# Start-up of the attention stage in column halves with separate PSUM banks for the first pair, and an earlier gating step on ScalarE in the expert stage

A Trainium2 kernel in raw Bass, reviewed for correctness before it was run.

## The reference

~~~python
import numpy as np
import jax
import jax.numpy as jnp
def _softmax(x, axis=-1):
    return jax.nn.softmax(x, axis=axis)
def _gelu(x):
    return jax.nn.gelu(x, approximate=True)
def _silu(x):
    return jax.nn.silu(x)
def _sigmoid(x):
    return jax.nn.sigmoid(x)
def _layernorm(x, axis=-1, eps=1e-05):
    m = jnp.mean(x, axis=axis, keepdims=True)
    v = jnp.var(x, axis=axis, keepdims=True)
    return (x - m) / jnp.sqrt(v + eps)
def _scatter_add(tgt, idx, src, axis=0):
    return tgt.at[idx].add(src)
def _segment_sum(src, seg, n):
    return jax.ops.segment_sum(src, seg, n)
kernel_name = 'mk_seq_postln_d1_jaxref_r4_9e87a6'
def setup_inputs(seed: int=0):
    np.random.seed(seed)
    _w = jnp.asarray
    def _L0_attn_setup():
        import jax, jax.numpy as jnp
        import numpy as np
        B, T, C = (64, 64, 256)
        N_HEAD, HEAD_SIZE, KV_RANK = (16, 64, 128)
        BLOCK_SIZE = 64
        key = jax.random.key(seed)
        ks = jax.random.split(key, 5)
        HD = N_HEAD * HEAD_SIZE
        def init(k, shape):
            fan_in = shape[0]
            bound = 1.0 / np.sqrt(fan_in)
            return jax.random.uniform(k, shape, jnp.float32, -bound, bound)
        return {'x': jax.random.normal(ks[0], (B, T, C), jnp.float32), 'w_kv_down': init(ks[1], (C, KV_RANK)), 'w_kv_up': init(ks[2], (KV_RANK, 2 * HD)), 'w_q': init(ks[3], (C, HD)), 'w_out': init(ks[4], (HD, C))}
    _L0_attn_in = _L0_attn_setup()
    def _L0_ffn_setup():
        import jax, jax.numpy as jnp
        import numpy as np
        DIM = 256
        NUM_EXPERTS = 8
        HIDDEN = 1024
        CAP_FACTOR = 2.0
        B, S = (4, 512)
        key = jax.random.key(seed)
        ks = jax.random.split(key, 6)
        scale_r = 1.0 / np.sqrt(DIM)
        scale_1 = 1.0 / np.sqrt(DIM)
        scale_2 = 1.0 / np.sqrt(HIDDEN)
        return {'x': jax.random.normal(ks[0], (B, S, DIM), dtype=jnp.float32), 'router_w': jax.random.uniform(ks[1], (NUM_EXPERTS, DIM), jnp.float32, -scale_r, scale_r), 'w1': jax.random.uniform(ks[2], (NUM_EXPERTS, DIM, HIDDEN), jnp.float32, -scale_1, scale_1), 'b1': jax.random.uniform(ks[3], (NUM_EXPERTS, HIDDEN), jnp.float32, -scale_1, scale_1), 'w2': jax.random.uniform(ks[4], (NUM_EXPERTS, HIDDEN, DIM), jnp.float32, -scale_2, scale_2), 'b2': jax.random.uniform(ks[5], (NUM_EXPERTS, DIM), jnp.float32, -scale_2, scale_2)}
    _L0_ffn_in = _L0_ffn_setup()
    _d = {'L0_attn_x': _L0_attn_in['x'], 'L0_attn_w_kv_down': _L0_attn_in['w_kv_down'], 'L0_attn_w_kv_up': _L0_attn_in['w_kv_up'], 'L0_attn_w_q': _L0_attn_in['w_q'], 'L0_attn_w_out': _L0_attn_in['w_out'], 'L0_ffn_router_w': _L0_ffn_in['router_w'], 'L0_ffn_w1': _L0_ffn_in['w1'], 'L0_ffn_b1': _L0_ffn_in['b1'], 'L0_ffn_w2': _L0_ffn_in['w2'], 'L0_ffn_b2': _L0_ffn_in['b2']}
    _x0 = _d['L0_attn_x']
    _d['L0_attn_x'] = jax.random.normal(jax.random.fold_in(jax.random.key(seed), 1), (8, 1024, 256), dtype=_x0.dtype)
    del _x0
    return _d
def reference(L0_attn_x, L0_attn_w_kv_down, L0_attn_w_kv_up, L0_attn_w_q, L0_attn_w_out, L0_ffn_router_w, L0_ffn_w1, L0_ffn_b1, L0_ffn_w2, L0_ffn_b2):
    def _L0_attn_ref(x, w_kv_down, w_kv_up, w_q, w_out):
        import jax, jax.numpy as jnp
        import numpy as np
        B, T, C = (64, 64, 256)
        N_HEAD, HEAD_SIZE, KV_RANK = (16, 64, 128)
        BLOCK_SIZE = 64
        Bx, Tx, Cx = x.shape
        HD = N_HEAD * HEAD_SIZE
        latent_kv = x @ w_kv_down
        kv = latent_kv @ w_kv_up
        k, v = (kv[..., :HD], kv[..., HD:])
        k = k.reshape(Bx, Tx, N_HEAD, HEAD_SIZE)
        v = v.reshape(Bx, Tx, N_HEAD, HEAD_SIZE)
        q = (x @ w_q).reshape(Bx, Tx, N_HEAD, HEAD_SIZE)
        scale = HEAD_SIZE ** (-0.5)
        att = jnp.einsum('bqhd,bkhd->bhqk', q, k) * scale
        causal = jnp.tril(jnp.ones((Tx, Tx), dtype=bool))
        att = jnp.where(causal, att, -jnp.inf)
        att = jax.nn.softmax(att, axis=-1)
        y = jnp.einsum('bhqk,bkhd->bqhd', att, v)
        y = y.reshape(Bx, Tx, HD)
        return y @ w_out
    def _L0_ffn_ref(x, router_w, w1, b1, w2, b2):
        import jax, jax.numpy as jnp
        import numpy as np
        DIM = 256
        NUM_EXPERTS = 8
        HIDDEN = 1024
        CAP_FACTOR = 2.0
        B, S = (4, 512)
        Bz, Sz, Dz = x.shape
        E = router_w.shape[0]
        capacity = max(1, int(Sz * CAP_FACTOR / E) + 1)
        scores = jax.nn.softmax(jnp.einsum('bsd,ed->bse', x, router_w), axis=-1)
        scores_t = jnp.swapaxes(scores, 1, 2)
        gate_vals, sel_idx = jax.lax.top_k(scores_t, capacity)
        b_idx = jnp.arange(Bz)[:, None, None]
        tokens = x[b_idx, sel_idx]
        h = jnp.einsum('becd,edh->bech', tokens, w1) + b1[None, :, None, :]
        h = jax.nn.gelu(h, approximate=False)
        y = jnp.einsum('bech,ehd->becd', h, w2) + b2[None, :, None, :]
        gated = y * gate_vals[..., None]
        out = jnp.zeros_like(x).at[b_idx, sel_idx].add(gated)
        return out
    x = L0_attn_x
    x = _layernorm(x + _L0_attn_ref(x, L0_attn_w_kv_down, L0_attn_w_kv_up, L0_attn_w_q, L0_attn_w_out), axis=-1)
    x = _layernorm(x + _L0_ffn_ref(x, L0_ffn_router_w, L0_ffn_w1, L0_ffn_b1, L0_ffn_w2, L0_ffn_b2), axis=-1)
    return x
_drawn_inputs = setup_inputs
def setup_inputs(seed=0):
    import zlib
    import numpy as np
    out = dict(_drawn_inputs(seed))
    spreads = {}
    factors = {'L0_attn_w_kv_down': 3.317,
     'L0_attn_w_kv_up': 3.225,
     'L0_attn_w_q': 8.0,
     'L0_attn_w_out': 3.342,
     'L0_ffn_b1': 8.0,
     'L0_ffn_b2': 8.0}
    for name, (base, spread) in spreads.items():
        noise = np.random.default_rng([zlib.crc32(name.encode()), seed]).standard_normal(out[name].shape)
        drawn = base * np.exp(spread * noise) if base else spread * noise
        out[name] = jnp.asarray(drawn.astype(out[name].dtype))
    for name, factor in factors.items():
        out[name] = (out[name] * factor).astype(out[name].dtype)
    return out
~~~

## The kernel before

This version passed the check below.

Parts that the change does not touch are left out, as marked.

~~~python
from contextlib import ExitStack
from dataclasses import dataclass
import numpy as np
import concourse.bass as bass
from concourse import mybir
F32 = mybir.dt.float32
F32R = mybir.dt.float32r
BF16 = mybir.dt.bfloat16
I32 = mybir.dt.int32
U32 = mybir.dt.uint32
ALU = mybir.AluOpType
ACT = mybir.ActivationFunctionType
AX = mybir.AxisListType
P = 128
B, T, C = 8, 1024, 256
NTOK = B * T
NH, HS, RANK = 16, 64, 128
HD = NH * HS
NPAIR = NH // 2
SCALE = HS ** -0.5
NE, HID = 8, 1024
CAP = int(T * 2.0 / NE) + 1
FULL = CAP // P
LEFT = FULL * P
ROUNDS = -(-CAP // 8)
EPS = 1e-5
KC = C // P
MASKED = -1e37
HALF = 512
QT = T // P
BH = B * NE
NA = 3
class Bridge:
    def __init__(self, sb, sem, xt):
        self.xt = xt
        self.xt_hi = sb("b_xt_hi", [P, KC, T], F32R)
# ... lines 37 to 47 left out
def attention_stage(nc, x_t, w_down, w_q, w_k, w_v, y_d, w_out, R):
    NPAIRS = B * NPAIR
    CH = 24
    Q_AT, K_AT, V_AT = (12, 15), (2, 5), (7, 9)
    with ExitStack() as ctx:
        sb = lambda n, s, d=F32: ctx.enter_context(nc.sbuf_tensor(n, s, d))
        pb = lambda n, s, d=F32: ctx.enter_context(nc.psum_tensor(n, s, d))
        sem = lambda n: ctx.enter_context(nc.semaphore(n))
# ... lines 56 to 101 left out
        def chunks(s):
            g, q, _ = step(s)
            return [((s if g == 0 else 8 + 2 * (s - 8)) + c, 4 * c, min(4, q + 1 - 4 * c)) for c in range(g + 1)]
        def halves(c):
            return slice(c * HALF, (c + 1) * HALF)
        def turned_in(s, k):
            return s_ps[k % 2][:, HALF:T] if s == 14 else t_ps[k % 2][:]
        def over_pairs(eng, first, slots):
            first()
            for n in range(NPAIRS):
                after = min(2, NPAIRS - 1 - n)
                for g in range(2):
                    slots(n, n % NPAIR, g, after)
        X_SPLIT = [(NPAIR - 2, s) for s in (0, 2, 4, 6)]
        L_AT = (10, 14)
        W_SPLIT = 4
        def x_piece(i):
            return i // 2, halves(i % 2)
        def placed(eng, n, i):
            if not (isinstance(n, int) and n == 0):
                if i == 0:
                    eng.wait_ge(q_placed, 64 * n)
                if i == 2:
                    eng.wait_ge(k_placed, 96 * n)
        def latents(n, m, s):
            return L_AT.index(s) if m == NPAIR - 2 and s in L_AT and not last_batch(n) else None
        def bank(n, c):
            return o_ps if c and isinstance(n, int) and n == 0 else j_ps
        WO_SPLIT = (0, 2, 4, 6)
        def wo_piece(w, i):
            return w[:, 2 * i:2 * i + 2, :]
        def last_batch(n):
            return isinstance(n, int) and n >= NPAIRS - NPAIR
        @block.gpsimd
        def _(pool):
            for free in (*pv_done, y_copied, *y_out):
                pool.sem_inc(free, 1)
            pool.memset(ident[:], 0.0).then_inc(const_ready, 1)
            pool.wait_ge(const_ready, 1)
            pool.affine_select(out=ident[:], in_=ident[:], compare_op=ALU.not_equal, fill=1.0, base=0,
                               pattern=[[-1, P]], channel_multiplier=1).then_inc(const_ready, 1)
            pool.wait_ge(const_ready, 2)
            pool.memset(mask[:], 0.0).then_inc(const_ready, 1)
            pool.wait_ge(const_ready, 3)
            pool.affine_select(out=mask[:, T - P:T], in_=mask[:, T - P:T], compare_op=ALU.is_ge, fill=-MASKED, base=0,
                               pattern=[[-1, P]], channel_multiplier=1).then_inc(const_ready, 1)
            for u in range(2):
                for h in range(2):
                    pool.memset(k_lz[u][h][:].bitcast(F32), 0.0).then_inc(const_ready, 1)
            def norm(n, s):
                q = step(s % 16)[1]
# ... lines 153 to 156 left out
            def weights_low(n, u):
                pool.wait_ge(w_high, n + 1)
                pool.sem_inc(passed, 1)
                pool.tensor_tensor(wqk_lo[u][:], wqk[u][:], wqk_hi[u][:].bitcast(F32), ALU.subtract).then_inc(w_low, 1)
            def first():
                weights_low(0, 0)
                weights_low(1, 1)
# ... lines 164 to 174 left out
        def _(sp):
            xt_v = x_t.rearrange("(k p) (b t) -> p k b t", p=P, t=T)
            def load_weights(m, u):
# ... lines 178 to 180 left out
                sp.dma_start(wv[u][:], w_v[:, bass.ds(m * P, P)]).then_inc(w_in[u], 16)
            def load_x(b):
                sp.dma_start(xt[:], xt_v[:, :, bass.ds(b, 1), :].rearrange("p k o t -> p k (o t)")).then_inc(x_in, 16)
            def store_y(b, m, g):
                sp.wait_ge(y_copied, 2 * (NPAIR * b + m) + g + 2)
                sp.sem_inc(passed, 1)
                sp.dma_start(y_d[bass.ds(2 * b + g, 1), :, bass.ds(m, 1), :].rearrange("o p m c -> p (o m c)"),
                             y[g][:]).then_inc(y_out[g], 16)
            def place_queries(n, u):
                sp.wait_ge(low_done, 4 * n + 2)
                sp.sem_inc(passed, 1)
                for h in range(2):
                    own, other = slice(64 * h, 64 * h + 64), slice(64 - 64 * h, 128 - 64 * h)
                    sp.dma_start(q_hl[u][h][own, :].bitcast(F32), q_high[own, :].bitcast(F32)).then_inc(q_placed, 16)
                    sp.dma_start(q_hl[u][h][other, :].bitcast(F32), q_low[own, :].bitcast(F32)).then_inc(q_placed, 16)
            def place_keys(n, u):
                sp.wait_ge(low_done, 4 * n + 4)
                sp.sem_inc(passed, 1)
                for h in range(2):
                    own, other = slice(64 * h, 64 * h + 64), slice(64 - 64 * h, 128 - 64 * h)
                    for rows in (own, other):
                        sp.dma_start(k_hh[u][h][rows, :].bitcast(F32), k_high[own, :].bitcast(F32)).then_inc(k_placed, 16)
                    sp.dma_start(k_lz[u][h][own, :].bitcast(F32), k_low[own, :].bitcast(F32)).then_inc(k_placed, 16)
            def turn(b, m, u, weights=True, keys=True, reload=True):
                n = NPAIR * b + m
                if reload and m_is(m, NPAIR - 4):
                    sp.wait_ge(x_low, 4 * b + 4)
                    sp.sem_inc(passed, 1)
                    load_x(b + 1)
                if weights:
                    sp.wait_ge(proj_done, 6 * n + 12)
                    sp.sem_inc(passed, 1)
                    load_weights((m + 3) & (NPAIR - 1), 1 - u)
# ... lines 214 to 216 left out
                if keys:
                    place_keys(n + 2, u)
                store_y(b, m, 1)
            def m_is(m, value):
                return isinstance(m, int) and m == value
            sp.dma_start(wd[:], w_down.rearrange("(k p) r -> p k r", p=P)).then_inc(wd_in, 16)
            load_x(0)
            load_weights(0, 0)
            load_weights(1, 1)
            sp.wait_ge(const_ready, 8)
            place_queries(0, 0)
            place_keys(0, 0)
            sp.wait_ge(proj_done, 6)
            load_weights(2, 0)
            place_queries(1, 1)
            place_keys(1, 1)
            with sp.Fori(0, B - 1) as b:
                with sp.Fori(0, 2) as j:
                    for u in range(2):
                        turn(b, 2 * j + u, u)
                for m in range(4, NPAIR):
                    turn(b, m, m % 2)
            sp.wait_ge(x_low, 4 * B)
            sp.dma_start(R.wo, w_out.rearrange("(m p) c -> p m c", p=P)).then_inc(R.wo_in, 16)
            for m in range(NPAIR):
                if m == NPAIR - 1:
                    sp.wait_ge(scores_done, 16 * (NPAIRS - 1))
                    sp.wait_ge(y_out[0], 16 * NPAIR + 1)
                    for c, part in enumerate(R.yt):
                        sp.dma_start(part, y_d[0][:, 2 * c:2 * c + 2, :]).then_inc(R.yt_in, 16)
                turn(B - 1, m, m % 2, weights=m + 3 < NPAIR, keys=m + 2 < NPAIR, reload=False)
        @block.tensor
        def _(pe):
            def scores(n, u, s):
# ... lines 251 to 253 left out
                for c in range(g + 1):
# ... lines 255 to 257 left out
                    mm = pe.matmul(out, q_hl[u][h][:, cols], k_lz[u][h][:, w], start=False, stop=True)
                mm.then_inc(scores_done, 1)
            def turn(n, s):
                pe.wait_ge(norm_done, 16 * n + s + 1)
                if s == 14:
                    pe.wait_ge(exp_done, 16 * n + 16)
                for k, first, count in chunks(s):
# ... lines 265 to 268 left out
                    for j in range(count):
                        mm = pe.transpose(turned_in(s, k)[:, j * P:(j + 1) * P],
                                          prob[s % 4][:, (first + j) * P:(first + j + 1) * P], ident[:])
                    mm.then_inc(turned, 1)
            def pv(n, u, g, tiles):
                if 0 in tiles:
# ... lines 275 to 283 left out
                                       prob_t[g][:, h, k, off:HALF], start=(k == 0), stop=(k == 4 * g + 3),
                                       skip_group_check=True)
                if 4 * g + 3 in tiles:
                    mm.then_inc(pv_done[g], 1)
            def project_l(b, c):
                first = isinstance(b, int) and b == 0
                if c == 0:
                    pe.wait_ge(x_low, 4 * b + 4)
                if first:
                    pe.wait_ge(wd_low, 1)
                elif c == 0:
                    pe.wait_ge(v_copied, 2 * NPAIR * b)
                else:
                    pe.wait_ge(low_done, 4 * NPAIR * b + 1)
                out = bank(b, c)
                for k in range(KC):
                    pe.matmul(out[:], wd_hi[:, k, :], xt_hi[:, k, halves(c)], start=(k == 0), stop=False)
                    pe.matmul(out[:], wd_hi[:, k, :], xt_lo[:, k, halves(c)], start=False, stop=False)
                    mm = pe.matmul(out[:], wd_lo[:, k, :], xt_hi[:, k, halves(c)], start=False, stop=(k == KC - 1))
                mm.then_inc(lat_done, 1)
            def latents_copied(b, c):
                pe.wait_ge(l_copied, 2 * b + c + 1)
            def project_q(n, u, c, fresh=False):
                first = isinstance(n, int) and n == 0
                if c == 0:
                    pe.wait_ge(w_low, n + 1)
                    pe.wait_ge(x_low, 4 * (n >> 3) + 4)
                if first:
                    latents_copied(0, c)
                elif fresh:
                    latents_copied(n >> 3, c)
                elif c == 0:
                    pe.wait_ge(v_copied, 2 * n)
                else:
                    pe.wait_ge(low_done, 4 * n + 1)
                out = bank(n, c)
                for k in range(KC):
                    pe.matmul(out[:], wqk_hi[u][:, k, :], xt_hi[:, k, halves(c)], start=(k == 0), stop=False)
                    pe.matmul(out[:], wqk_hi[u][:, k, :], xt_lo[:, k, halves(c)], start=False, stop=False)
                    mm = pe.matmul(out[:], wqk_lo[u][:, k, :], xt_hi[:, k, halves(c)], start=False, stop=(k == KC - 1))
                mm.then_inc(proj_done, 1)
            def project_k(n, u, c):
                if c == 0:
                    pe.wait_ge(l_low, 2 * (n >> 3) + 2)
                pe.wait_ge(low_done, 4 * n + (1 if isinstance(n, int) and n == 0 else 2) + c)
                out = bank(n, c)
                pe.matmul(out[:], wqk_hi[u][:, KC, :], lat_hi[:, halves(c)], start=True, stop=False)
                pe.matmul(out[:], wqk_hi[u][:, KC, :], lat_lo[:, halves(c)], start=False, stop=False)
                pe.matmul(out[:], wqk_lo[u][:, KC, :], lat_hi[:, halves(c)], start=False, stop=True
                          ).then_inc(proj_done, 1)
            def project_v(n, u, c):
                first = isinstance(n, int) and n == 0
                if c == 0:
                    pe.wait_ge(w_in[u], 48 * (n >> 1) + 48)
                    pe.wait_ge(l_copied, 2 * (n >> 3) + 2)
                if first:
                    pe.wait_ge(low_done, 3 + c)
                elif c == 0:
                    pe.wait_ge(low_done, 4 * n + 4)
                else:
                    pe.wait_ge(v_copied, 2 * n + 1)
                for j in range(4):
                    k = 4 * c + j
                    mm = pe.matmul(bank(n, c)[:, j * P:(j + 1) * P], lat[:, k * P:(k + 1) * P], wv[u][:],
                                   start=True, stop=True)
                mm.then_inc(proj_done, 1)
            def keys_ready(n):
                pe.wait_ge(q_placed, 64 * n + 64)
                pe.wait_ge(k_placed, 96 * n + 96)
            def first():
                pe.wait_ge(const_ready, 8)
                for c in range(2):
                    project_l(0, c)
                for c in range(2):
                    project_q(0, 0, c)
                for c in range(2):
                    project_k(0, 0, c)
                for c in range(2):
                    project_v(0, 0, c)
                keys_ready(0)
                scores(0, 0, 0)
                scores(0, 0, 1)
                pe.wait_ge(exp_done, 1)
                scores(0, 0, 2)
                for c in range(2):
                    project_q(1, 1, c)
            values_0 = {14: [0, 1, 2, 3]}
            values_1 = {1: [0, 1, 2, 3], 4: [4, 5, 6, 7]}
            def slots(n, m, g, after):
                u = m % 2
                first = isinstance(n, int) and n == 0
                for s in range(8 * g, 8 * g + 8):
                    if s + 3 < 16:
                        pe.wait_ge(exp_done, 16 * n + s + 2)
                        scores(n, u, s + 3)
                    elif after:
                        if s == 13:
                            keys_ready(n + 1)
                        pe.wait_ge(exp_done, 16 * n + s + 2)
                        scores(n + 1, 1 - u, s + 3 - 16)
# ... lines 384 to 400 left out
        def _(act):
            def exp(n, s):
                q = step(s % 16)[1]
                act.wait_ge(max_done, 16 * n + s + 1)
                act.activation(prob[s % 4][:, 0:(q + 1) * P], s_ps[s % 2][:, 0:(q + 1) * P], ACT.Exp, scale=-1.0,
                               bias=neg_max[:, s % 4:s % 4 + 1],
                               accum_out=total[:, s % 4:s % 4 + 1]).then_inc(exp_done, 1)
            def high(n, u, i):
                act.wait_ge(proj_done, 6 * n + i + 1)
                placed(act, n, i)
                act.activation((q_high if i < 2 else k_high)[:, halves(i % 2)], bank(n, i % 2)[:], ACT.Copy,
                               scale=-SCALE if i < 2 else 1.0).then_inc(high_done, 1)
            def copy_v(n, u, c):
                act.wait_ge(proj_done, 6 * n + 5 + c)
                act.activation(v[u][:, 4 * c:4 * c + 4, :], bank(n, c)[:].rearrange("p (j c) -> p j c", c=P),
                               ACT.Copy).then_inc(v_copied, 1)
            def weights_high(n, u):
                act.wait_ge(w_in[u], 48 * (n >> 1) + 48)
                if not (isinstance(n, int) and n < 2):
                    act.wait_ge(proj_done, 6 * n - 8)
                act.activation(wqk_hi[u][:], wqk[u][:], ACT.Copy).then_inc(w_high, 1)
            def x_split(b, i):
                k, cols = x_piece(i)
                if i == 0:
                    act.wait_ge(x_in, 16 * b + 16)
                    if not (isinstance(b, int) and b == 0):
                        act.wait_ge(proj_done, 6 * NPAIR * b - 4)
                act.activation(xt_hi[:, k, cols], xt[:, k, cols], ACT.Copy).then_inc(x_high, 1)
            def l_split(b, i):
                act.wait_ge(lat_done, 2 * b + i + 1)
                if not (isinstance(b, int) and b == 0):
                    act.wait_ge(proj_done, 6 * NPAIR * b)
                act.activation(lat[:, halves(i)], bank(b, i)[:], ACT.Copy).then_inc(l_copied, 1)
                act.wait_ge(l_copied, 2 * b + i + 1)
                act.activation(lat_hi[:, halves(i)], lat[:, halves(i)], ACT.Copy).then_inc(l_high, 1)
            def wo_high(i):
                if i == 0:
                    act.wait_ge(R.wo_in, 16)
                    act.wait_ge(proj_done, 6 * NPAIRS - 4)
                act.activation(wo_piece(R.wo_hi, i), wo_piece(R.wo, i), ACT.Copy).then_inc(R.wo_high, 1)
            def first():
                act.wait_ge(wd_in, 16)
                act.activation(wd_hi[:], wd[:], ACT.Copy).then_inc(wd_high, 1)
                for i in range(4):
                    x_split(0, i)
                weights_high(0, 0)
                for i in range(2):
                    l_split(0, i)
                weights_high(1, 1)
                for i in range(4):
                    high(0, 0, i)
                for c in range(2):
                    copy_v(0, 0, c)
                exp(0, 0)
                exp(0, 1)
                high(1, 1, 0)
            def slots(n, m, g, after):
                u = m % 2
                for s in range(8 * g, 8 * g + 8):
# ... lines 460 to 476 left out
                    for k, b0, count in chunks(s):
                        if k % 2 == 0:
                            act.wait_ge(turned, CH * n + k + 1)
                            act.wait_ge(pv_done[g], n + 1)
                            act.activation(prob_t[g][:, h, b0:b0 + count, q % 4 * P:(q % 4 + 1) * P],
                                           turned_in(s, k)[:, 0:count * P].rearrange("p (j c) -> p j c", c=P),
                                           ACT.Copy).then_inc(copied[0], 1)
                    if s - 1 in Q_AT and after >= 2:
                        high(n + 2, u, Q_AT.index(s - 1))
            over_pairs(act, first, slots)
        @block.vector
        def _(dve):
# ... lines 489 to 493 left out
                dve.tensor_tensor_reduce(part, part, mask[:, T - (q + 1) * P:T], 1.0, -MASKED, ALU.add, ALU.min,
                                         neg_max[:, s % 4:s % 4 + 1]).then_inc(max_done, 1)
            def invert(n, s):
                dve.wait_ge(exp_done, 16 * n + s + 1)
                dve.reciprocal(inv[:, s % 4:s % 4 + 1], total[:, s % 4:s % 4 + 1]).then_inc(inv_done, 1)
            def low(n, u, i):
                dve.wait_ge(high_done, 4 * n + i + 1)
                placed(dve, n, i)
                cols = halves(i % 2)
                if i < 2:
                    ins = dve.scalar_tensor_tensor(out=q_low[:, cols], in0=bank(n, i % 2)[:], scalar=-SCALE,
                                                   in1=q_high[:, cols].bitcast(F32), op0=ALU.mult, op1=ALU.subtract)
                else:
                    ins = dve.tensor_tensor(k_low[:, cols], bank(n, i % 2)[:], k_high[:, cols].bitcast(F32), ALU.subtract)
                ins.then_inc(low_done, 1)
            def copy_y(n, g):
                dve.wait_ge(pv_done[g], n + 2)
                dve.wait_ge(y_out[g], 16 * n + 1)
                dve.tensor_copy(y[g][:], o_ps[:]).then_inc(y_copied, 1)
            def x_split(b, i):
                k, cols = x_piece(i)
                dve.wait_ge(x_high, 4 * b + i + 1)
                dve.tensor_tensor(xt_lo[:, k, cols], xt[:, k, cols], xt_hi[:, k, cols].bitcast(F32), ALU.subtract
                                  ).then_inc(x_low, 1)
            def l_split(b, i):
                dve.wait_ge(l_high, 2 * b + i + 1)
                dve.tensor_tensor(lat_lo[:, halves(i)], lat[:, halves(i)], lat_hi[:, halves(i)].bitcast(F32),
                                  ALU.subtract).then_inc(l_low, 1)
            def wo_low(i):
                dve.wait_ge(R.wo_high, i + 1)
                dve.tensor_tensor(wo_piece(R.wo_lo, i), wo_piece(R.wo, i), wo_piece(R.wo_hi, i).bitcast(F32),
                                  ALU.subtract).then_inc(R.wo_low, 1)
            def first():
                dve.wait_ge(wd_high, 1)
                dve.tensor_tensor(wd_lo[:], wd[:], wd_hi[:].bitcast(F32), ALU.subtract).then_inc(wd_low, 1)
                for i in range(4):
                    x_split(0, i)
                for i in range(2):
                    l_split(0, i)
                for i in range(4):
                    low(0, 0, i)
                maximum(0, 0)
                maximum(0, 1)
                invert(0, 0)
                maximum(0, 2)
                invert(0, 1)
# ... lines 540 to 601 left out
def turn_lists(pe, K, ident, first_ps, second_ps):
    pe.wait_ge(K.maxed, ROUNDS)
    pe.wait_ge(K.kept, 1)
    for kind, rows in enumerate((K.inds, K.vals)):
        for f in range(FULL):
            mm = pe.transpose(second_ps[:, kind, f * BH:(f + 1) * BH], rows[BH:P, (FULL - 1 - f) * P:(FULL - f) * P],
                              ident[BH:P, BH:P])
    mm.then_inc(K.second_turned, 1)
    for kind, rows in enumerate((K.inds, K.vals)):
        for f in range(FULL):
            mm = pe.transpose(first_ps[:, kind, f * BH:(f + 1) * BH], rows[0:BH, 1 + f * P:1 + (f + 1) * P],
                              ident[0:BH, 0:BH])
    mm.then_inc(K.first_turned, 1)
def copy_second(act, K, second_ps):
    act.wait_ge(K.second_turned, 1)
    act.activation(K.second[:], second_ps, ACT.Copy).then_inc(K.second_copied, 1)
def copy_first(dve, K, first_ps):
    dve.wait_ge(K.first_turned, 1)
    dve.tensor_copy(K.first[:], first_ps).then_inc(K.first_copied, 1)
def flip_second(pe, K, flip, flip_ps):
    pe.wait_ge(K.second_copied, 1)
    pe.matmul(flip_ps, flip[:], K.second[:], start=True, stop=True).then_inc(K.flipped, 1)
def merge_lists(dve, K, flip_ps):
    dve.wait_ge(K.first_copied, 1)
    dve.wait_ge(K.flipped, 1)
    dve.tensor_tensor(K.keep[:], K.first[:, 1, :], flip_ps[:, 1, :], ALU.is_ge).then_inc(K.merge_step, 1)
    dve.tensor_tensor(K.step[:], K.first[:, 0, :], flip_ps[:, 0, :], ALU.subtract).then_inc(K.merge_step, 1)
    dve.wait_ge(K.merge_step, 2)
    dve.tensor_tensor(K.step[:], K.step[:], K.keep[:], ALU.mult).then_inc(K.merge_step, 1)
# ... lines 631 to 633 left out
    dve.tensor_tensor(K.idx[:].rearrange("p f b e -> p (f b e)"), K.step[:], flip_ps[:, 0, :],
                      ALU.add).then_inc(K.merged, 1)
def two_lists(bank):
    return bank[:, 0:2 * FULL * BH].rearrange("p (k f) -> p k f", k=2)
def output_stage(nc, x, router_t, w1, y_d, x1_d, acc_d, R, L):
    G = NTOK // HALF
    UNITS = all_units()
    MQ = 2
    NQ = NPAIR // MQ
    SCORE_AT = 2 * NA
    ROUNDS_AT = [0 if n <= SCORE_AT else 4 for n in range(G)]
    STARTS = [min(ROUNDS, sum(ROUNDS_AT[:n])) for n in range(G)] + [ROUNDS]
    with ExitStack() as ctx:
        sb = lambda n, s, d=F32: ctx.enter_context(nc.sbuf_tensor(n, s, d))
        pb = lambda n, s, d=F32: ctx.enter_context(nc.psum_tensor(n, s, d))
        sem = lambda n: ctx.enter_context(nc.semaphore(n))
# ... lines 650 to 669 left out
        K = Choice(sb, sem, "ca_", sb("ca_score", [P, HALF])[:], L.idx[0], L.gate[0])
# ... lines 671 to 689 left out
        def low_parts(n):
            return range(NQ) if n < 2 else range(1)
        def values_ready(eng, n):
            eng.wait_ge(y_low, sum(len(low_parts(i)) for i in range(n + 1)))
            if n >= 2:
                eng.wait_ge(y_low_p, (NQ - 1) * (n - 1))
        @block.sync
        def _(sp):
            def load_y(n):
                for c in range(NQ):
                    sp.dma_start(yt[n % 2][c], y_d[n][:, c * MQ:(c + 1) * MQ, :]).then_inc(y_in[n % 2], 16)
            def load_x(n):
                sp.dma_start(xin[n % 2][:], rows(x, n)).then_inc(xx_in[n % 2], 16)
            load_y(1)
            sp.dma_start(rw[:], router_t.rearrange("(k p) e -> p k e", p=P)).then_inc(rw_in, 16)
            for n in range(2):
                load_x(n)
            for g in range(2):
                sp.wait_ge(R.y_out[g], 16 * B * NPAIR + 1)
            for n in range(2, G):
                values_ready(sp, n - 2)
# ... lines 711 to 717 left out
        def _(pool):
            pool.memset(ident[:], 0.0).then_inc(const_ready, 1)
            pool.memset(expo[:], -0.5).then_inc(const_ready, 1)
            pool.memset(L.flip[:], 0.0).then_inc(const_ready, 1)
            pool.wait_ge(const_ready, 3)
            pool.affine_select(out=ident[:], in_=ident[:], compare_op=ALU.not_equal, fill=1.0, base=0,
                               pattern=[[-1, P]], channel_multiplier=1).then_inc(const_ready, 1)
            pool.affine_select(out=L.flip[:], in_=L.flip[:], compare_op=ALU.not_equal, fill=1.0, base=1 - P,
                               pattern=[[1, P]], channel_multiplier=1).then_inc(const_ready, 1)
# ... lines 727 to 999 left out
def expert_stage(nc, w1, b1, w2, b2, L, x1_d, acc_d, out):
    NV = 2 * NE
    UNITS = all_units()
    LAST = len(UNITS) - 1
    HC = HID // P
    HB = 4
    RB = 4
    PS = 4
    PER = 3
    TURN_AT = -(-ROUNDS // PER)
    FB = 8
    NF = NA * NE
    EARLY = list(range(2 * NA))
    with ExitStack() as ctx:
        sb = lambda n, s, d=F32: ctx.enter_context(nc.sbuf_tensor(n, s, d))
        pb = lambda n, s, d=F32: ctx.enter_context(nc.psum_tensor(n, s, d))
        sem = lambda n: ctx.enter_context(nc.semaphore("e_" + n))
# ... lines 1017 to 1037 left out
        K = Choice(sb, lambda n: ctx.enter_context(nc.semaphore(n)), "cb_", L.score, L.idx[1], L.gate[1])
# ... lines 1039 to 1098 left out
        LATE = [2 * b + h for b in range(NA, B) for h in range(2)]
        GROUPS = EARLY + LATE
        END = units_of(NV - 1)[0].i
# ... lines 1102 to 1166 left out
        def _(pool):
# ... lines 1168 to 1191 left out
            def weights_low(n, c):
                whole, high, low = quarter(n, c)
                pool.wait_ge(w_high, 4 * n + c + 1)
                pool.tensor_tensor(low, whole, high.bitcast(F32), ALU.subtract).then_inc(w_low, 1)
            def spread(k):
                v = k % FB
# ... lines 1198 to 1218 left out
            def fix_scatter():
# ... lines 1220 to 1223 left out
                pool.indirect_dma_start(out=out, out_offset=bass.IndirectOffsetOnAxis(ap=left[0:NF, 0:1], axis=0),
                                        in_=fix[:], in_offset=None, bounds_check=NTOK - 1).then_inc(fix_out, 16)
            pool.memset(expo[:], -0.5).then_inc(const_ready, 1)
            pool.wait_ge(const_ready, 1)
            for c in (2, 3):
                weights_low(0, c)
# ... lines 1230 to 1251 left out
        def _(pe):
            def turn(x):
# ... lines 1254 to 1261 left out
                for k in range(KC):
                    for q in range(len(x.tiles)):
                        rows = x.rows(q)
                        mm = pe.transpose(t_ps[k][:, q * P:q * P + rows], tok[v][0:rows, q, k * P:(k + 1) * P],
                                          ident[0:rows, 0:rows])
                    mm.then_inc(turned, 1)
            def hidden(x):
                N, u = x.width(), x.n % 2
# ... lines 1270 to 1275 left out
                for m in range(HC):
                    pe.wait_ge(gelu_done, HC * x.i + m + 1)
                    out = h_ps[m % HB][:, 0:N]
                    for k in range(KC):
# ... lines 1280 to 1282 left out
                        mm = pe.matmul(out, w1_lo[u][:, w], tok_hi[:, k, 0:N], start=False, stop=(k == KC - 1))
                    mm.then_inc(h_done, 1)
            def outputs(x):
                u = x.n % 2
# ... lines 1287 to 1289 left out
                for q in range(len(x.tiles)):
# ... lines 1291 to 1293 left out
                    for m in range(HC):
# ... lines 1295 to 1299 left out
                        mm = pe.matmul(out, hid_lo[:, m, cols], w2_hi[u][:, w], start=False, stop=(m == HC - 1))
                    mm.then_inc(y_done, 1)
                    if q == 1 and x.i in (TURN_AT, TURN_AT + 1):
                        pe.wait_ge(t_low, 2 * x.i + 4)
# ... lines 1304 to 1314 left out
        def _(act):
            def weights_high(n, c):
# ... lines 1317 to 1319 left out
                if c == 2:
                    act.wait_ge(w2_in, 16 * n + 16)
                act.activation(high, whole, ACT.Copy).then_inc(w_high, 1)
            def tokens_high(x):
                N = x.width()
                for k in range(KC):
                    act.wait_ge(turned, 2 * x.i + k + 1)
                    act.activation(tok_hi[:, k, 0:N], t_ps[k][:, 0:N], ACT.Copy).then_inc(t_high, 1)
            def gated(x):
                for q in range(len(x.tiles)):
                    rows = x.rows(q)
# ... lines 1331 to 1346 left out
            for x in UNITS:
                N = x.width()
# ... lines 1349 to 1354 left out
                    act.activation(raw[m % RB][:, 0:N], h_ps[m % HB][:, 0:N], ACT.Gelu, bias=b1s[x.n % 2][:, m:m + 1]
                                   ).then_inc(gelu_done, 1)
                if x.i < LAST:
                    tokens_high(UNITS[x.i + 1])
                if x.i == TURN_AT:
                    keep_places(act, K, L.base)
                for k in early_group(x, 2) + ended(x.i - 2):
                    close(k)
                for c in quarters(x):
                    if step_of(x) == 0:
                        act.wait_ge(g_done, x.before + 1)
                    weights_high(x.n + 1, c)
                gated(x)
                if x.i == TURN_AT:
                    copy_second(act, K, two_lists(t_ps[0]))
            for k in ended(LAST - 1):
                close(k)
        @block.vector
        def _(dve):
            def tokens_low(x):
                N = x.width()
                for k in range(KC):
                    dve.wait_ge(t_high, 2 * x.i + k + 1)
                    dve.tensor_tensor(tok_lo[:, k, 0:N], t_ps[k][:, 0:N], tok_hi[:, k, 0:N].bitcast(F32),
                                      ALU.subtract).then_inc(t_low, 1)
            def hidden_low(x, m):
                N = x.width()
                dve.wait_ge(h_high, HC * x.i + m + 1)
                dve.tensor_tensor(hid_lo[:, m, 0:N], raw[m % RB][:, 0:N], hid_hi[:, m, 0:N].bitcast(F32),
                                  ALU.subtract).then_inc(h_low, 1)
            def measure(k):
                v = k % FB
# ... lines 1387 to 1389 left out
                for j in range(4):
                    dve.wait_ge(f_stat, 4 * k + j + 1)
                    dve.sem_inc(passed, 1)
                    ins = dve.bn_aggr(mv[v][:, j, :], stats[v][:, j, :])
                ins.then_inc(f_mv, 1)
            def close(k):
                v = k % FB
                dve.wait_ge(f_rstd, k + 1)
                for j in range(4):
                    ins = dve.tensor_scalar(fin[v][:, j, :], fin[v][:, j, :], mv[v][:, j, 0:1], rstd[v][:, j:j + 1],
                                            ALU.subtract, ALU.mult)
                ins.then_inc(f_closed_last, 1)
            def choose_left():
                last = slice(CAP - 1, CAP)
# ... lines 1404 to 1407 left out
                dve.tensor_tensor(keep_left[:], K.vals[0:BH, 0:1], far[:, 1:2], ALU.is_ge).then_inc(left_step, 1)
                dve.tensor_tensor(step_left[:], K.inds[0:BH, 0:1], far[:, 0:1], ALU.subtract).then_inc(left_step, 1)
                dve.wait_ge(left_step, 2)
                dve.tensor_tensor(step_left[:], step_left[:], keep_left[:], ALU.mult).then_inc(left_step, 1)
# ... lines 1412 to 1423 left out
            for c in range(2):
                whole, high, low = quarter(0, c)
                dve.wait_ge(w_high, c + 1)
                dve.tensor_tensor(low, whole, high.bitcast(F32), ALU.subtract).then_inc(w_low_first, 1)
            tokens_low(UNITS[0])
            for x in UNITS:
# ... lines 1430 to 1468 left out
def post_ln_attention_moe(nc, x, x_t, w_down, w_k, w_v, w_q, w_out, router_t, w1, b1, w2, b2, out):
    y_d = nc.dram_tensor("y_d", (2 * B, P, NPAIR, HALF), F32).ap()
    x1_d = nc.dram_tensor("x1_d", (NTOK, C), F32).ap()
    acc_d = nc.dram_tensor("acc_d", (NTOK, C), F32).ap()
    with ExitStack() as ctx:
        sb = lambda n, s, d=F32: ctx.enter_context(nc.sbuf_tensor(n, s, d))
        sem = lambda n: ctx.enter_context(nc.semaphore(n))
        L = Lists(sb, sem)
        with ExitStack() as both:
            R = Bridge(lambda n, s, d=F32: both.enter_context(nc.sbuf_tensor(n, s, d)), sem, L.xt)
# ... lines 1479 to 1481 left out
def kernel(**inputs):
# ... lines 1483 to 1503 left out
    for name, value in laid.items():
        arrays[name] = np.ascontiguousarray(value)
        args.append(nc.dram_tensor(name, arrays[name].shape, mybir.dt.from_np(arrays[name].dtype),
                                   kind="ExternalInput").ap())
    out = nc.dram_tensor("out", (NTOK, C), F32, kind="ExternalOutput").ap()
# ... lines 1509 to 1512 left out
~~~

## The change

The change shortens the fill of the attention pipeline. Batch 0 of x arrives in two column halves, and the first pair's query and key projections go to idle PSUM banks (`t_ps` and the upper halves of `s_ps`), so they no longer wait for each other's evacuation. Projections, high/low splits and placement DMAs of that pair run half by half, so the first eight score steps start once half 0 is placed; `keys_ready(0)` gates step 8. In the expert stage ScalarE runs `gated(x)` before the closing and weight-splitting work.

~~~diff
--- before.py
+++ after.py
@@ -114,20 +114,28 @@
                     slots(n, n % NPAIR, g, after)
         X_SPLIT = [(NPAIR - 2, s) for s in (0, 2, 4, 6)]
         L_AT = (10, 14)
         W_SPLIT = 4
-        def x_piece(i):
+        def x_piece(b, i):
+            if isinstance(b, int) and b == 0:
+                return i % 2, halves(i // 2)
             return i // 2, halves(i % 2)
         def placed(eng, n, i):
             if not (isinstance(n, int) and n == 0):
                 if i == 0:
-                    eng.wait_ge(q_placed, 64 * n)
+                    eng.wait_ge(q_placed, 64 * n + 64)
                 if i == 2:
-                    eng.wait_ge(k_placed, 96 * n)
+                    eng.wait_ge(k_placed, 96 * n + 96)
         def latents(n, m, s):
             return L_AT.index(s) if m == NPAIR - 2 and s in L_AT and not last_batch(n) else None
-        def bank(n, c):
-            return o_ps if c and isinstance(n, int) and n == 0 else j_ps
+        def bank(n, c, queries=False, keys=False):
+            if not (isinstance(n, int) and n == 0):
+                return j_ps[:]
+            if queries or keys:
+                return s_ps[0 if queries else 1][:, HALF:T] if c else t_ps[0 if queries else 1][:]
+            return (o_ps if c else j_ps)[:]
+        def in_order(n, i):
+            return (0, 2, 1, 3)[i] if isinstance(n, int) and n == 0 else i
         WO_SPLIT = (0, 2, 4, 6)
         def wo_piece(w, i):
             return w[:, 2 * i:2 * i + 2, :]
         def last_batch(n):
@@ -185,23 +193,28 @@
                 sp.wait_ge(y_copied, 2 * (NPAIR * b + m) + g + 2)
                 sp.sem_inc(passed, 1)
                 sp.dma_start(y_d[bass.ds(2 * b + g, 1), :, bass.ds(m, 1), :].rearrange("o p m c -> p (o m c)"),
                              y[g][:]).then_inc(y_out[g], 16)
+            def queries(u, cols):
+                for h in range(2):
+                    own, other = slice(64 * h, 64 * h + 64), slice(64 - 64 * h, 128 - 64 * h)
+                    sp.dma_start(q_hl[u][h][own, cols].bitcast(F32), q_high[own, cols].bitcast(F32)).then_inc(q_placed, 16)
+                    sp.dma_start(q_hl[u][h][other, cols].bitcast(F32), q_low[own, cols].bitcast(F32)).then_inc(q_placed, 16)
+            def keys_of(u, cols):
+                for h in range(2):
+                    own, other = slice(64 * h, 64 * h + 64), slice(64 - 64 * h, 128 - 64 * h)
+                    for rows in (own, other):
+                        sp.dma_start(k_hh[u][h][rows, cols].bitcast(F32), k_high[own, cols].bitcast(F32)
+                                     ).then_inc(k_placed, 16)
+                    sp.dma_start(k_lz[u][h][own, cols].bitcast(F32), k_low[own, cols].bitcast(F32)).then_inc(k_placed, 16)
             def place_queries(n, u):
                 sp.wait_ge(low_done, 4 * n + 2)
                 sp.sem_inc(passed, 1)
-                for h in range(2):
-                    own, other = slice(64 * h, 64 * h + 64), slice(64 - 64 * h, 128 - 64 * h)
-                    sp.dma_start(q_hl[u][h][own, :].bitcast(F32), q_high[own, :].bitcast(F32)).then_inc(q_placed, 16)
-                    sp.dma_start(q_hl[u][h][other, :].bitcast(F32), q_low[own, :].bitcast(F32)).then_inc(q_placed, 16)
+                queries(u, slice(0, T))
             def place_keys(n, u):
                 sp.wait_ge(low_done, 4 * n + 4)
                 sp.sem_inc(passed, 1)
-                for h in range(2):
-                    own, other = slice(64 * h, 64 * h + 64), slice(64 - 64 * h, 128 - 64 * h)
-                    for rows in (own, other):
-                        sp.dma_start(k_hh[u][h][rows, :].bitcast(F32), k_high[own, :].bitcast(F32)).then_inc(k_placed, 16)
-                    sp.dma_start(k_lz[u][h][own, :].bitcast(F32), k_low[own, :].bitcast(F32)).then_inc(k_placed, 16)
+                keys_of(u, slice(0, T))
             def turn(b, m, u, weights=True, keys=True, reload=True):
                 n = NPAIR * b + m
                 if reload and m_is(m, NPAIR - 4):
                     sp.wait_ge(x_low, 4 * b + 4)
@@ -219,14 +232,18 @@
                 store_y(b, m, 1)
             def m_is(m, value):
                 return isinstance(m, int) and m == value
             sp.dma_start(wd[:], w_down.rearrange("(k p) r -> p k r", p=P)).then_inc(wd_in, 16)
-            load_x(0)
+            for c in range(2):
+                sp.dma_start(xt[:, :, halves(c)], xt_v[:, :, 0, halves(c)]).then_inc(x_in, 16)
             load_weights(0, 0)
             load_weights(1, 1)
             sp.wait_ge(const_ready, 8)
-            place_queries(0, 0)
-            place_keys(0, 0)
+            for c in range(2):
+                sp.wait_ge(low_done, 2 * c + 1)
+                queries(0, halves(c))
+                sp.wait_ge(low_done, 2 * c + 2)
+                keys_of(0, halves(c))
             sp.wait_ge(proj_done, 6)
             load_weights(2, 0)
             place_queries(1, 1)
             place_keys(1, 1)
@@ -286,21 +303,21 @@
                 if 4 * g + 3 in tiles:
                     mm.then_inc(pv_done[g], 1)
             def project_l(b, c):
                 first = isinstance(b, int) and b == 0
-                if c == 0:
-                    pe.wait_ge(x_low, 4 * b + 4)
                 if first:
+                    pe.wait_ge(x_low, 2 * c + 2)
                     pe.wait_ge(wd_low, 1)
                 elif c == 0:
+                    pe.wait_ge(x_low, 4 * b + 4)
                     pe.wait_ge(v_copied, 2 * NPAIR * b)
                 else:
                     pe.wait_ge(low_done, 4 * NPAIR * b + 1)
                 out = bank(b, c)
                 for k in range(KC):
-                    pe.matmul(out[:], wd_hi[:, k, :], xt_hi[:, k, halves(c)], start=(k == 0), stop=False)
-                    pe.matmul(out[:], wd_hi[:, k, :], xt_lo[:, k, halves(c)], start=False, stop=False)
-                    mm = pe.matmul(out[:], wd_lo[:, k, :], xt_hi[:, k, halves(c)], start=False, stop=(k == KC - 1))
+                    pe.matmul(out, wd_hi[:, k, :], xt_hi[:, k, halves(c)], start=(k == 0), stop=False)
+                    pe.matmul(out, wd_hi[:, k, :], xt_lo[:, k, halves(c)], start=False, stop=False)
+                    mm = pe.matmul(out, wd_lo[:, k, :], xt_hi[:, k, halves(c)], start=False, stop=(k == KC - 1))
                 mm.then_inc(lat_done, 1)
             def latents_copied(b, c):
                 pe.wait_ge(l_copied, 2 * b + c + 1)
             def project_q(n, u, c, fresh=False):
@@ -308,37 +325,40 @@
                 if c == 0:
                     pe.wait_ge(w_low, n + 1)
                     pe.wait_ge(x_low, 4 * (n >> 3) + 4)
                 if first:
-                    latents_copied(0, c)
+                    pass
                 elif fresh:
                     latents_copied(n >> 3, c)
                 elif c == 0:
                     pe.wait_ge(v_copied, 2 * n)
                 else:
                     pe.wait_ge(low_done, 4 * n + 1)
-                out = bank(n, c)
+                out = bank(n, c, queries=True)
                 for k in range(KC):
-                    pe.matmul(out[:], wqk_hi[u][:, k, :], xt_hi[:, k, halves(c)], start=(k == 0), stop=False)
-                    pe.matmul(out[:], wqk_hi[u][:, k, :], xt_lo[:, k, halves(c)], start=False, stop=False)
-                    mm = pe.matmul(out[:], wqk_lo[u][:, k, :], xt_hi[:, k, halves(c)], start=False, stop=(k == KC - 1))
+                    pe.matmul(out, wqk_hi[u][:, k, :], xt_hi[:, k, halves(c)], start=(k == 0), stop=False)
+                    pe.matmul(out, wqk_hi[u][:, k, :], xt_lo[:, k, halves(c)], start=False, stop=False)
+                    mm = pe.matmul(out, wqk_lo[u][:, k, :], xt_hi[:, k, halves(c)], start=False, stop=(k == KC - 1))
                 mm.then_inc(proj_done, 1)
             def project_k(n, u, c):
-                if c == 0:
-                    pe.wait_ge(l_low, 2 * (n >> 3) + 2)
-                pe.wait_ge(low_done, 4 * n + (1 if isinstance(n, int) and n == 0 else 2) + c)
-                out = bank(n, c)
-                pe.matmul(out[:], wqk_hi[u][:, KC, :], lat_hi[:, halves(c)], start=True, stop=False)
-                pe.matmul(out[:], wqk_hi[u][:, KC, :], lat_lo[:, halves(c)], start=False, stop=False)
-                pe.matmul(out[:], wqk_lo[u][:, KC, :], lat_hi[:, halves(c)], start=False, stop=True
+                if isinstance(n, int) and n == 0:
+                    pe.wait_ge(l_low, c + 1)
+                else:
+                    if c == 0:
+                        pe.wait_ge(l_low, 2 * (n >> 3) + 2)
+                    pe.wait_ge(low_done, 4 * n + 2 + c)
+                out = bank(n, c, keys=True)
+                pe.matmul(out, wqk_hi[u][:, KC, :], lat_hi[:, halves(c)], start=True, stop=False)
+                pe.matmul(out, wqk_hi[u][:, KC, :], lat_lo[:, halves(c)], start=False, stop=False)
+                pe.matmul(out, wqk_lo[u][:, KC, :], lat_hi[:, halves(c)], start=False, stop=True
                           ).then_inc(proj_done, 1)
             def project_v(n, u, c):
                 first = isinstance(n, int) and n == 0
                 if c == 0:
                     pe.wait_ge(w_in[u], 48 * (n >> 1) + 48)
                     pe.wait_ge(l_copied, 2 * (n >> 3) + 2)
                 if first:
-                    pe.wait_ge(low_done, 3 + c)
+                    pass
                 elif c == 0:
                     pe.wait_ge(low_done, 4 * n + 4)
                 else:
                     pe.wait_ge(v_copied, 2 * n + 1)
@@ -347,21 +367,21 @@
                     mm = pe.matmul(bank(n, c)[:, j * P:(j + 1) * P], lat[:, k * P:(k + 1) * P], wv[u][:],
                                    start=True, stop=True)
                 mm.then_inc(proj_done, 1)
             def keys_ready(n):
-                pe.wait_ge(q_placed, 64 * n + 64)
-                pe.wait_ge(k_placed, 96 * n + 96)
+                pe.wait_ge(q_placed, 64 * n + 128)
+                pe.wait_ge(k_placed, 96 * n + 192)
             def first():
-                pe.wait_ge(const_ready, 8)
                 for c in range(2):
                     project_l(0, c)
                 for c in range(2):
                     project_q(0, 0, c)
-                for c in range(2):
                     project_k(0, 0, c)
                 for c in range(2):
                     project_v(0, 0, c)
-                keys_ready(0)
+                pe.wait_ge(const_ready, 8)
+                pe.wait_ge(q_placed, 64)
+                pe.wait_ge(k_placed, 96)
                 scores(0, 0, 0)
                 scores(0, 0, 1)
                 pe.wait_ge(exp_done, 1)
                 scores(0, 0, 2)
@@ -373,8 +393,10 @@
                 u = m % 2
                 first = isinstance(n, int) and n == 0
                 for s in range(8 * g, 8 * g + 8):
                     if s + 3 < 16:
+                        if first and s + 3 == 8:
+                            keys_ready(0)
                         pe.wait_ge(exp_done, 16 * n + s + 2)
                         scores(n, u, s + 3)
                     elif after:
                         if s == 13:
@@ -405,33 +427,35 @@
                 act.activation(prob[s % 4][:, 0:(q + 1) * P], s_ps[s % 2][:, 0:(q + 1) * P], ACT.Exp, scale=-1.0,
                                bias=neg_max[:, s % 4:s % 4 + 1],
                                accum_out=total[:, s % 4:s % 4 + 1]).then_inc(exp_done, 1)
             def high(n, u, i):
-                act.wait_ge(proj_done, 6 * n + i + 1)
+                act.wait_ge(proj_done, 6 * n + in_order(n, i) + 1)
                 placed(act, n, i)
-                act.activation((q_high if i < 2 else k_high)[:, halves(i % 2)], bank(n, i % 2)[:], ACT.Copy,
+                act.activation((q_high if i < 2 else k_high)[:, halves(i % 2)],
+                               bank(n, i % 2, queries=i < 2, keys=i >= 2), ACT.Copy,
                                scale=-SCALE if i < 2 else 1.0).then_inc(high_done, 1)
             def copy_v(n, u, c):
                 act.wait_ge(proj_done, 6 * n + 5 + c)
-                act.activation(v[u][:, 4 * c:4 * c + 4, :], bank(n, c)[:].rearrange("p (j c) -> p j c", c=P),
+                act.activation(v[u][:, 4 * c:4 * c + 4, :], bank(n, c).rearrange("p (j c) -> p j c", c=P),
                                ACT.Copy).then_inc(v_copied, 1)
             def weights_high(n, u):
                 act.wait_ge(w_in[u], 48 * (n >> 1) + 48)
                 if not (isinstance(n, int) and n < 2):
                     act.wait_ge(proj_done, 6 * n - 8)
                 act.activation(wqk_hi[u][:], wqk[u][:], ACT.Copy).then_inc(w_high, 1)
             def x_split(b, i):
-                k, cols = x_piece(i)
-                if i == 0:
-                    act.wait_ge(x_in, 16 * b + 16)
-                    if not (isinstance(b, int) and b == 0):
-                        act.wait_ge(proj_done, 6 * NPAIR * b - 4)
+                k, cols = x_piece(b, i)
+                if isinstance(b, int) and b == 0:
+                    act.wait_ge(x_in, 16 * (i // 2) + 16)
+                elif i == 0:
+                    act.wait_ge(x_in, 16 * b + 32)
+                    act.wait_ge(proj_done, 6 * NPAIR * b - 4)
                 act.activation(xt_hi[:, k, cols], xt[:, k, cols], ACT.Copy).then_inc(x_high, 1)
             def l_split(b, i):
                 act.wait_ge(lat_done, 2 * b + i + 1)
                 if not (isinstance(b, int) and b == 0):
                     act.wait_ge(proj_done, 6 * NPAIR * b)
-                act.activation(lat[:, halves(i)], bank(b, i)[:], ACT.Copy).then_inc(l_copied, 1)
+                act.activation(lat[:, halves(i)], bank(b, i), ACT.Copy).then_inc(l_copied, 1)
                 act.wait_ge(l_copied, 2 * b + i + 1)
                 act.activation(lat_hi[:, halves(i)], lat[:, halves(i)], ACT.Copy).then_inc(l_high, 1)
             def wo_high(i):
                 if i == 0:
@@ -446,9 +470,9 @@
                 weights_high(0, 0)
                 for i in range(2):
                     l_split(0, i)
                 weights_high(1, 1)
-                for i in range(4):
+                for i in (0, 2, 1, 3):
                     high(0, 0, i)
                 for c in range(2):
                     copy_v(0, 0, c)
                 exp(0, 0)
@@ -496,23 +520,24 @@
             def invert(n, s):
                 dve.wait_ge(exp_done, 16 * n + s + 1)
                 dve.reciprocal(inv[:, s % 4:s % 4 + 1], total[:, s % 4:s % 4 + 1]).then_inc(inv_done, 1)
             def low(n, u, i):
-                dve.wait_ge(high_done, 4 * n + i + 1)
+                dve.wait_ge(high_done, 4 * n + in_order(n, i) + 1)
                 placed(dve, n, i)
                 cols = halves(i % 2)
                 if i < 2:
-                    ins = dve.scalar_tensor_tensor(out=q_low[:, cols], in0=bank(n, i % 2)[:], scalar=-SCALE,
+                    ins = dve.scalar_tensor_tensor(out=q_low[:, cols], in0=bank(n, i % 2, queries=True), scalar=-SCALE,
                                                    in1=q_high[:, cols].bitcast(F32), op0=ALU.mult, op1=ALU.subtract)
                 else:
-                    ins = dve.tensor_tensor(k_low[:, cols], bank(n, i % 2)[:], k_high[:, cols].bitcast(F32), ALU.subtract)
+                    ins = dve.tensor_tensor(k_low[:, cols], bank(n, i % 2, keys=True), k_high[:, cols].bitcast(F32),
+                                            ALU.subtract)
                 ins.then_inc(low_done, 1)
             def copy_y(n, g):
                 dve.wait_ge(pv_done[g], n + 2)
                 dve.wait_ge(y_out[g], 16 * n + 1)
                 dve.tensor_copy(y[g][:], o_ps[:]).then_inc(y_copied, 1)
             def x_split(b, i):
-                k, cols = x_piece(i)
+                k, cols = x_piece(b, i)
                 dve.wait_ge(x_high, 4 * b + i + 1)
                 dve.tensor_tensor(xt_lo[:, k, cols], xt[:, k, cols], xt_hi[:, k, cols].bitcast(F32), ALU.subtract
                                   ).then_inc(x_low, 1)
             def l_split(b, i):
@@ -529,9 +554,9 @@
                 for i in range(4):
                     x_split(0, i)
                 for i in range(2):
                     l_split(0, i)
-                for i in range(4):
+                for i in (0, 2, 1, 3):
                     low(0, 0, i)
                 maximum(0, 0)
                 maximum(0, 1)
                 invert(0, 0)
@@ -1357,17 +1382,17 @@
                 if x.i < LAST:
                     tokens_high(UNITS[x.i + 1])
                 if x.i == TURN_AT:
                     keep_places(act, K, L.base)
+                gated(x)
+                if x.i == TURN_AT:
+                    copy_second(act, K, two_lists(t_ps[0]))
                 for k in early_group(x, 2) + ended(x.i - 2):
                     close(k)
                 for c in quarters(x):
                     if step_of(x) == 0:
                         act.wait_ge(g_done, x.before + 1)
                     weights_high(x.n + 1, c)
-                gated(x)
-                if x.i == TURN_AT:
-                    copy_second(act, K, two_lists(t_ps[0]))
             for k in ended(LAST - 1):
                 close(k)
         @block.vector
         def _(dve):
~~~

## The check

The check is the build for the chip, then a run in the instruction-level simulator with its race detector on. The run must end, and the outputs must be finite and agree with the reference within bounds. The ways it can end:

A. it passes
B. a data race: two accesses to the same memory (SBUF, PSUM or DRAM) that nothing orders, a PSUM bank conflict among them
C. a semaphore race: a wait that different increments can meet, or an increment or clear that is not ordered with a wait and can change what the wait sees
D. deadlock or hang: instructions wait on each other for ever, whether the build finds the cycle, the simulator stops, or the run times out
E. NaN or inf turns up in an output or on the way
F. wrong values: finite, but they differ from the reference by more than the check allows
G. a read of memory that was never written or still holds another tile's data, or an access out of bounds
H. the build refuses the kernel: no space, an operand or instruction that the hardware rules do not allow, or a check of the builder such as low-precision accumulation
I. the chip stops the program with an error

## The review, before the run

**Partial waits on shared DMA semaphores (least trusted).** SP issues two loads back to back, `sp.dma_start(xt[:, :, halves(c)], ...).then_inc(x_in, 16)`, with no wait between them. ScalarE waits `x_in, 16 * (i // 2) + 16`, so pieces 0 and 1 need only 16 of the 32 increments in flight.

The Trainium skill's page "DMA: Bandwidth & Descriptors" says that each of up to 16 engines posts its own +1, and that completion is not FIFO per issuing engine. For example, eight engines finishing both loads give 16 while the other eight still owe half 0. Nothing orders the second load after the wait, so different increments can meet it.

The same shape occurs twice more:
- `pe.wait_ge(q_placed, 64)` is meant for the four half-0 query DMAs. The half-1 DMAs, also on `q_placed`, need only `low_done >= 3`, not completion of half 0.
- `pe.wait_ge(k_placed, 96)` is meant for the six half-0 key DMAs. The next six need only `low_done >= 4`.

Elsewhere in the visible code the old kernel avoids this. `w_in[u]` and `y_out[g]` are split by slot, and `q_placed`/`k_placed` were awaited only at full totals with the next group held back by `placed`. The only escape is a checker that takes DMAs of one issuing queue as completing in order.

**Semaphore totals after pair 0.** Pair 0 now adds 128 and 192. `placed` at `64 * n + 64` and `96 * n + 96` means pair n-1 is finished; n=1 gives 128 and 192. `keys_ready(1)` gives 192 and 288, the exact totals after pair 1. `x_in` for batch 1 is 48 = 32 + 16, and `load_x(1)` waits for `x_low >= 4`. These are safe.

**Order of the first pair.** PE emits q0, k0, q1, k1, v0, v1. `in_order` maps i = 0, 2, 1, 3 to 0, 1, 2, 3, and ACT and DVE loop in that order. `low_done` 1 to 4 therefore means q0, k0, q1, k1, matching SP's waits `2 * c + 1` and `2 * c + 2`. `x_piece(0, i)` gives both k of half 0 first, so `x_low >= 2` is right for `project_l(0, 0)`.

**PSUM banks.**
- `project_v` overwrites `j_ps` and `o_ps` after `l_copied >= 2`, so both latent reads are done.
- Score steps 0 to 7 write only the lower halves of `s_ps`, which are other banks than q1 and k1. Step 8 follows `keys_ready(0)`, hence all four `low` reads.
- Transposes into `t_ps` need `norm_done`, which follows exp, max and DVE's `low` in program order.
- `project_q(1, 1, 0)` waits `v_copied >= 2`.

**Columns and constants.** Steps 0 to 7 have q of 0 to 3, so queries and keys lie in half 0. PE's `const_ready` wait now sits before the scores, which are its first use of `k_lz`; `ident` comes later. SP still waits for 8 before writing `k_lz`.

**Shapes.** `bank` now returns an AP; slicing and `rearrange` on it match existing use of `turned_in`. `xt_v[:, :, 0, halves(c)]` is [128, 2, 512], as is its destination.

**Start-up deadlock.** The first pair's projections on PE need only loads and splits. SP's placements need `low_done`, which needs those projections. There is no cycle.

**Expert stage.** `gated(x)` now precedes `close` and `weights_high(x.n + 1, c)`. It uses the current expert's gates. The `g_done` wait for `x.before + 1` only becomes easier to meet. A cycle through `gated(x)` would need it to depend on `close` or `weights_high` of the same unit, for example through Pool work placed behind `weights_low`. Pool's loop is not shown, so a small risk remains.

**Numerics.** The products and the high/low split are unchanged, and PSUM groups start cleanly in each bank.

Chances: A 27%, B 7%, C 56%, D 6%, E 0.5%, F 1%, G 1%, H 1%, I 0.5%.

Forecast: C

## The result

The version failed with a semaphore race.

~~~text
SemaphoreRace: Activation (I-19808) waits for semaphore $111 b_x_in >= 16, which can be met by SP (I-3339) (incremented it to 16) and also by SP (I-3340) (incremented it to 32): on hardware the wait may pass after either.
~~~

## Why

**The fault.** SP now brings batch 0 of x in as two DMAs on one semaphore, with nothing between them:

`for c in range(2):`
`    sp.dma_start(xt[:, :, halves(c)], xt_v[:, :, 0, halves(c)]).then_inc(x_in, 16)`

ScalarE waits for a partial total: `act.wait_ge(x_in, 16 * (i // 2) + 16)`. For pieces 0 and 1 that is 16; for pieces 2 and 3 it is 32. In the printed code the only `x_in` waits for 16 are those of pieces 0 and 1, because later batches wait for `16 * b + 32`, at least 48.

Both loads can be in flight when ScalarE waits. Their +16s go into the same counter, so 16 does not say that the first load has finished. The tool names the two SP increments, to 16 and to 32, as both able to meet the wait.

**Why the old form passed.** One `load_x(0)` raised `x_in` to 16. The next load waited on `x_low >= 4 * b + 4`, which ScalarE's splits, and so its wait, must precede. In the printed code only one load at a time was outstanding on `x_in`.

**Repair (no repair is shown; everything here is not run).** The smallest cure for the reported wait is a second semaphore for the second half of batch 0. Pieces 0 and 1 wait for `x_in >= 16`, and pieces 2 and 3 wait for 16 on the new one. `x_in` then holds 16 after batch 0, so the later wait returns to `16 * b + 16`. This removes the ambiguity itself and keeps both loads overlapped.

**The same shape again.** `pe.wait_ge(q_placed, 64)` and `pe.wait_ge(k_placed, 96)` are meant for the half-0 placements. The half-1 placements on the same semaphores need only `low_done` values of 3 and 4, not completion of half 0. They should get the same treatment: half 0 on its own pair of semaphores, half 1 on `q_placed` and `k_placed`. The totals after pair 0 would then be 64 and 96, so the old thresholds in `placed` and `keys_ready` come back. The half-0 placements must still be complete before any rewrite of `q_high` and `k_high`. The visible ScalarE order puts `exp(0, 0)` before `high(1, 1, 0)`, which should do it.

**Unrelated lines.** The new banks in `bank`, the `in_order` renumbering, the later `const_ready` wait and the earlier `gated(x)` play no part in this message.

**Not settled.** The report names one wait. Whether the placement waits would be reported next, and whether the bank moves and the expert-stage reordering pass, is not shown.

## On a chip

It can do harm on a chip: the Trainium skill's page "DMA: Bandwidth & Descriptors" says that up to 16 engines each post their own +1, and that with two DMAs in flight on one semaphore a wait can pass early and stale data was read on trn2. Here ScalarE could split columns of `xt` that have not landed. That this kernel would read stale columns was not run on a chip.

## The review in hindsight

The review was right, and the first section decided it. It set the two unseparated loads on `x_in` against the partial wait for 16. It then showed with numbers that eight engines finishing both loads reach 16 while the other eight still owe half 0. It also checked that nothing orders the second load after the wait, and that is what the tool reported.

One real flaw is the 27% left on a pass. It rested on "The only escape is a checker that takes DMAs of one issuing queue as completing in order." The page it cited denies that order on hardware, and the old kernel's own style pointed the same way: on `x_in` itself, the next load was held behind `x_low`. The review quoted other semaphores for that habit; it noted that `load_x(1)` waits for `x_low >= 4` only later, under the totals, and did not use it here, though it is the closest comparison.

The two placement waits it listed are a sound reading of the code, though this run neither confirms nor clears them.

## What to carry to other kernels

When one DMA is split into pieces so that a consumer can start on the first, check every wait for less than the full total. If both pieces can be in flight together on the same semaphore, the partial value does not identify the first piece. Give each piece in flight its own semaphore, or hold the later DMA back until the consumer's wait has passed. A wait for the sum of all DMAs in flight on a semaphore does not have this ambiguity; check that no further DMA can add to the semaphore before that sum has been reached.
